# A change to a kernel

A Trainium2 kernel in raw Bass. Each change is traced through the code before it is run; then its result is given, and at the end why.

## The inputs

From the reference program:

~~~python
kernel_name = 'mk_metaformer_d1_conv_nhwc128_74a292'
~~~

The reference program's inputs, by name, type and shape:

~~~text
x: float32 [1, 384, 384, 128]
L0_conv_mask: float32 [1, 384, 384]
L0_conv_ln_g: float32 [128]
L0_conv_ln_b: float32 [128]
L0_conv_Wl: float32 [128, 128]
L0_conv_bl: float32 [128]
L0_conv_Wr: float32 [128, 128]
L0_conv_br: float32 [128]
L0_conv_Wgl: float32 [128, 128]
L0_conv_bgl: float32 [128]
L0_conv_Wgr: float32 [128, 128]
L0_conv_bgr: float32 [128]
L0_conv_cg: float32 [128]
L0_conv_cb: float32 [128]
L0_conv_Wo: float32 [128, 128]
L0_conv_bo: float32 [128]
L0_conv_Wg: float32 [128, 128]
L0_conv_bg: float32 [128]
L0_ffn_gate_w: float32 [64, 128]
L0_ffn_gate_b: float32 [64]
L0_ffn_weight1: float32 [64, 129, 512]
L0_ffn_weight2: float32 [64, 513, 128]
~~~

## The kernel

This version passes the check below. Parts that the changes do not touch are left out, as marked.

~~~python
import concourse.bass as bass
from concourse import mybir
from contextlib import ExitStack
F32 = mybir.dt.float32
F32R = mybir.dt.float32r
U32 = mybir.dt.uint32
ALU = mybir.AluOpType
ACT = mybir.ActivationFunctionType
AX = mybir.AxisListType
N = 384
C = 128
E, H, O, K = 64, 512, 128, 8
P = 128
T = N // P
TOKENS = N * N
HC = H // P
CW = 8
CG = C // CW
IB = 16
NB = N // IB
CONV_EPS1, CONV_EPS2 = 1e-6, 1e-5
LN_EPS = 1e-5
HALF = N // 2
GROUP = 4
# ... lines 25 to 30 left out
def after(eng, sem, count):
    if isinstance(count, int) and count <= 0:
        return
    eng.wait_ge(sem, count)
# ... lines 35 to 41 left out
    def number(self, more=0, each=1):
        return self.q * (self.body * each) + (self.k * each + more)
    def group(self, size, more=0):
        return self.q * (self.body // size) + (self.k // size + more)
    def exists(self):
        return not isinstance(self.q, int) or 0 <= self.number() < self.count
def steps(eng, step, count, body, lead, first=1, more=0):
    for n in range(-lead, first * body):
        step(Step(n // body, n % body, body, count))
    whole = count // body
    with eng.Fori(first, whole - 1) as q:
        for k in range(body):
            step(Step(q, k, body, count))
    for n in range((whole - 1) * body, (whole + 1) * body + more):
        step(Step(n // body, n % body, body, count))
def mk_metaformer(nc, x, mask, ln_g, ln_b, Wl, bl, Wr, br, Wgl, bgl, Wgr, bgr, cg, cb, Wo, bo, Wg, bg,
                  gate_w, gate_b, weight1, weight2, out):
    sides_d = nc.dram_tensor("sides_scratch", [2, CG, T, P, NB, IB * CW], F32).ap()
    prod_d = nc.dram_tensor("product_scratch", [C, N, N], F32).ap()
    xn_d = nc.dram_tensor("normal_scratch", [HALF, P, 2, T, C], F32).ap()
    x_rows = x.rearrange("a i (t p) c -> (a i) p t c", t=T)
    out_rows = out.rearrange("a i (t p) c -> (a i) p t c", t=T)
    out_tokens = out.rearrange("a i j c -> (a i j) c")
    def tensors(stack):
        def sb(name, shape, dt=F32):
            return stack.enter_context(nc.sbuf_tensor(name, shape, dt))
        def pb(name, shape, dt=F32):
            return stack.enter_context(nc.psum_tensor(name, shape, dt))
        def sem(name):
            return stack.enter_context(nc.semaphore(name))
        return sb, pb, sem
    with ExitStack() as keep:
# ... lines 74 to 80 stand in the diff
        with ExitStack() as early:
            sb, _, _ = tensors(early)
            w_hi = sb("w_hi", [C, 4 * C], F32R)
            w_lo = sb("w_lo", [C, 4 * C], F32R)
            mask_T = sb("mask_T", [P, T, N])
            prepare(nc, tensors, ident, w_hi, w_lo, wg_c, wo_c, bo_bc, gate_wT, gate_b2, mask_T,
# ... lines 87 to 102 stand in the diff
    column = "(c o) -> c o"
    with ExitStack() as stack:
        sb, pb, sem = tensors(stack)
# ... lines 106 to 116 left out
        ones = sb("ones", [P, P])
# ... lines 118 to 121 left out
        wop = sb("wop", [C, C])
# ... lines 123 to 125 left out
        ps_o = pb("ps_o", [P, C])
# ... lines 127 to 139 left out
        block = stack.enter_context(nc.Block())
# ... lines 141 to 159 left out
        def _(pool):
            pool.memset(ident[:], 0.0).then_inc(ident_done, 1)
            pool.wait_ge(ident_done, 1)
            pool.affine_select(out=ident[:], in_=ident[:], compare_op=ALU.not_equal, fill=1.0,
                               base=0, pattern=[[-1, P]], channel_multiplier=1).then_inc(ident_done, 1)
        @block.vector
        def _(dve):
# ... lines 167 to 172 left out
            dve.tensor_scalar(cb_wide[:], ones[:], cb_col[:], None, ALU.mult)
            dve.tensor_scalar(wp[:], w_all[:], g_col[:], None, ALU.mult)
            dve.tensor_scalar(wop[:], wo_raw[:], cg_col[:], None, ALU.mult).then_inc(folded, 1)
# ... lines 176 to 182 stand in the diff
            dve.tensor_copy(w_hi[:], wc[:, 0:4 * C]).then_inc(vec, 1)
            dve.wait_ge(vec, 3)
            dve.tensor_tensor(w_lo[:], wc[:, 0:4 * C], w_hi[:].bitcast(F32), ALU.subtract)
# ... lines 186 to 191 left out
        def _(pe):
# ... lines 193 to 254 left out
def half_variance(pool, st, s):
    pool.tensor_tensor(s[:, 1], st[:, :, 1], st[:, :, 4], ALU.subtract)
    pool.tensor_tensor(s[:, 2], st[:, :, 2], st[:, :, 5], ALU.add)
    pool.drain()
    pool.tensor_tensor(s[:, 0], s[:, 1], s[:, 1], ALU.mult)
    pool.tensor_scalar(s[:, 2], s[:, 2], 4.0 / C, 4 * LN_EPS, ALU.mult, ALU.add)
    pool.drain()
    pool.tensor_tensor(s[:, 1], s[:, 2], s[:, 0], ALU.add)
    pool.drain()
def project(nc, tensors, x_rows, sides_d, xn_d, ident, w_hi, w_lo, mask_T):
    U = IB
    AHEAD_STATS, AHEAD_NORM, AHEAD_T, AHEAD_SPLIT = 8, 3, 2, 1
    with ExitStack() as stack:
        sb, pb, sem = tensors(stack)
        xin = sb("xin", [P, U, T * C])
        st = sb("st", [P, U, T, 6])
# ... lines 271 to 275 left out
        gates = sb("gates", [P, 2 * T, 2 * C])
        stage = sb("stage", [P, 2, T, 2, CG, IB // 2, CW, 2])
# ... lines 278 to 291 left out
        gated = sem("p1_gated")
        stored = [sem(f"p1_stored{n}") for n in range(2)]
        block = stack.enter_context(nc.Block())
# ... lines 295 to 302 left out
            def store(b, buf, piece):
                t, side = divmod(piece, 2)
                if piece == 0:
                    sp.wait_ge(gated, (b + 1) * IB * T)
                sp.dma_start(sides_d[side, :, t, :, bass.ds(b, 1), :].rearrange("g p b n -> p g (b n)"),
                             stage[:, buf, t, side].rearrange("p g i c z -> p g (i c z)")).then_inc(stored[buf], 16)
# ... lines 309 to 368 left out
            def step(row):
                if (row + AHEAD_SPLIT).exists():
                    split(row + AHEAD_SPLIT)
                if row.exists():
                    gate(row)
                if (row + AHEAD_STATS).exists():
                    stats(row + AHEAD_STATS)
# ... lines 376 to 395 left out
            def step(row):
                if (row + AHEAD_STATS).exists() and row.k % 2 == 0:
                    scales(row + AHEAD_STATS)
# ... lines 399 to 422 left out
            def step(row):
                if row.exists():
                    projections(row, (0,))
                if (row + AHEAD_T).exists():
                    transposes(row + AHEAD_T)
                if row.exists():
                    projections(row, (1, 2))
            steps(pe, step, N, U, AHEAD_T)
        @block.scalar
        def _(act):
# ... lines 433 to 454 left out
            def step(row):
                if (row + AHEAD_SPLIT).exists():
                    upper(row + AHEAD_SPLIT)
                if (row + AHEAD_NORM).exists():
                    normalise(row + AHEAD_NORM)
# ... lines 460 to 483 stand in the diff
        def _(sp):
            def load(g, buf):
                for piece in range(2 * T):
                    side, t = divmod(piece, T)
                    after(sp, lo_done, (g - 1) * (2 * CW) + 2 * piece + 2 * min(piece, 1))
                    sp.dma_start(raw[:, buf, side, t].rearrange("p i c z -> p (i c z)"),
                                 sides_d[side, bass.ds(g, 1), t].rearrange("g p b n -> p (g b n)")
                                 ).then_inc(loaded[buf], 16)
            load(0, 0)
            load(1, 1)
            with sp.Fori(1, CG // 2) as gg:
                for buf in range(2):
                    load(gg * 2 + buf, buf)
# ... lines 497 to 501 left out
        def _(act):
            def upper(ch):
# ... lines 504 to 506 left out
                    after(act, loaded[1], (g + 1) // 2 * (16 * 2 * T))
# ... lines 508 to 520 stand in the diff
                if (ch + 1).exists():
# ... lines 522 to 529 stand in the diff
        @block.vector
        def _(dve):
            def lower(ch):
                for side in range(2):
                    dve.wait_ge(hi_done, ch.number(side + 1, 2))
                    if side == 0:
                        after(dve, summed, ch.number(-RT, RT))
                    dve.tensor_tensor(lo[ch.k % U][:, side].rearrange("p t (i z) -> p (t i) z", z=2), part(ch, side),
# ... lines 538 to 555 stand in the diff
                if not ch.exists():
# ... lines 557 to 564 stand in the diff
                        pe.matmul(ps[k * RT + r][:], hi[k][:, 0, t, at], hi[k][:, 1, t, :],
                                  start=(t == 0), stop=False)
                        pe.matmul(ps[k * RT + r][:], hi[k][:, 0, t, at], lo[k][:, 1, t, :],
                                  start=False, stop=False)
                        last = pe.matmul(ps[k * RT + r][:], lo[k][:, 0, t, at], hi[k][:, 1, t, :],
# ... lines 570 to 596 stand in the diff
        logits = sb("logits", [P, 2, GT])
        top_v = sb("top_v", [P, 2, K])
        top_i = sb("top_i", [P, 2, K], U32)
# ... lines 600 to 611 stand in the diff
        w1_in = sem("p3_w1")
        xn_in = [sem(f"p3_xn_in{n}") for n in range(XN)]
        scales_done = sem("p3_scales")
# ... lines 615 to 621 stand in the diff
        l_done = sem("p3_l")
        xcp_done = sem("p3_xcp")
# ... lines 624 to 630 stand in the diff
        exp_done = sem("p3_exp")
# ... lines 632 to 634 left out
        block = stack.enter_context(nc.Block())
        def slot(step):
            return step.k // BATCH % 2
# ... lines 638 to 656 stand in the diff
            def store(pair):
                k = pair.k
                sp.wait_ge(x1_done, pair.number(2, 2))
                sp.dma_start(out_pairs[bass.ds(pair.number(), 1)].rearrange("n p h t c -> p (n h t) c"),
                             x1[:, k].rearrange("p h (t c) -> p (h t) c", t=T)).then_inc(stored[k], 16)
            def load_normal(pair):
                after(sp, xT_done, pair.number(2 - 2 * XN, 2))
                sp.dma_start(xn[:, pair.k % XN].rearrange("p h t c -> p (h t c)"),
                             xn_d[bass.ds(pair.number(), 1)].rearrange("n p h t c -> p (n h t c)")
                             ).then_inc(xn_in[pair.k % XN], 16)
            def step(pair):
                if (pair + LOAD_XN).exists():
                    load_normal(pair + LOAD_XN)
                if (pair + LOAD).exists():
# ... lines 671 to 678 stand in the diff
                        sp.dma_start(w1_a[:, g], first_layer(weight1, g)).then_inc(w1_in, 16)
            steps(sp, step, HALF, U, LOAD, first=2)
            sp.wait_ge(w1_in, 16 * (GR // 2))
            for k in range(U):
# ... lines 683 to 696 stand in the diff
                pool.wait_ge(scales_done, seen.group(BATCH, 3))
                after(pool, x1T_done, pair.number(2 - 2 * X1N, 2))
                at = slice(columns(seen, 1, 0).start, columns(seen, 1, 1).stop)
                pool.tensor_tensor(x1n[:, pair.k % X1N].rearrange("p h t c -> p (h t) c"),
                                   x1[:, pair.k].rearrange("p h (t c) -> p (h t) c", c=C),
                                   small[:, slot(seen), 3, at].rearrange("p (n o) -> p n o", o=1)
                                   .broadcast_to([P, 2 * T, C]), ALU.mult).then_inc(x1n_done, 1)
# ... lines 704 to 718 stand in the diff
                better_root(pool, s[:, 3], s[:, 1], s[:, 0], s[:, 2]).then_inc(scales_done, 1)
                pool.drain()
            def keep_found(pair):
                g, place = pair.group(GROUP), pair.k // GROUP
                pool.wait_ge(top_found, pair.group(GROUP, 1))
                pool.tensor_copy(cand_v[:, bass.ds(g, 1), :].rearrange("p g k -> p (g k)"),
                                 top_v[:, place, :]).then_inc(kept, 1)
                pool.wait_ge(place_done, pair.group(GROUP, 1))
                pool.tensor_copy(cand_i[:, bass.ds(g, 1), :].rearrange("p g k -> p (g k)"),
                                 top_i[:, place, :]).then_inc(kept, 1)
            def step(pair):
                if (pair - ADD).exists():
                    for h in range(2):
                        residual(pair - ADD, h)
                if (pair - NORM1).exists():
                    x1_normalise(pair - NORM1)
                ended = pair - EXPS
                if ended.exists() and ended.k % GROUP == GROUP - 1:
                    keep_found(ended)
                first = pair - pair.k % BATCH
                if isinstance(pair.q, int) and pair.number() >= HALF + RECORD:
                    if pair.number() < HALF + RECORD + 2:
                        (variances, scales)[pair.number() - (HALF + RECORD)](pair)
                elif pair.k % BATCH < 2 and ((first - 1 + PRODUCT).exists() or (first - (RECORD + BATCH)).exists()):
                    (variances, scales)[pair.k % BATCH](pair)
            steps(pool, step, HALF, U, PRODUCT, first=2, more=8)
        @block.tensor
        def _(pe):
            def tokens(pair, h):
                pe.wait_ge(xn_in[pair.k % XN], pair.group(XN, 1) * 16)
                after(pe, xcp_done, pair.number(h, 2))
# ... lines 750 to 762 stand in the diff
                for t in range(T):
                    last = pe.matmul(ps_g[:, t * C:(t + 1) * C], xnT[pair.k % 2 * 2 + h][:, t * P:(t + 1) * P], wg_c[:],
# ... lines 765 to 773 stand in the diff
# ... lines 774 to 778 left out
                elif pair.number() == LATE:
                    after(pe, x1cp_done, pair.number(0, 2))
                    if h:
                        pe.wait_ge(xcp_done, 2 * HALF)
# ... lines 783 to 794 left out
# ... lines 795 to 809 stand in the diff
            def tokens(pair, h):
                act.wait_ge(xT_done, pair.number(h + 1, 2))
                after(act, g_done, pair.number(h - 3, 2))
                act.activation(xnT[pair.k % 2 * 2 + h][:], ps_x[:], ACT.Copy).then_inc(xcp_done, 1)
            def gate(pair, h):
# ... lines 815 to 820 stand in the diff
                bank = ps_x if late(pair) and h else ps_t
                act.activation(x1T[pair.k % 2 * 2 + h][:], bank[:], ACT.Copy).then_inc(x1cp_done, 1)
            def expert_logits(pair):
                unit, place = pair.k % GROUP, pair.k // GROUP
# ... lines 825 to 828 left out
                act.activation(logits[:, place, unit * N:(unit + 1) * N], ps_l[:],
                               ACT.Identity, bias=gate_b2[:]).then_inc(log_done, 1)
            def exponentials(pair):
                g, place = pair.group(GROUP), pair.k // GROUP
                act.wait_ge(neg_done, pair.group(GROUP, 1))
                act.wait_ge(place_done, pair.group(GROUP, 1))
                act.activation(logits[:, place, :], logits[:, place, :], ACT.Exp, bias=neg_max[:, place:place + 1],
                               accum_out=exp_sum[:, bass.ds(g, 1)]).then_inc(exp_done, 1)
# ... lines 837 to 843 stand in the diff
                    expert_logits(pair - LOGITS)
# ... lines 845 to 851 stand in the diff
            dve.wait_ge(st_set, 1)
# ... lines 853 to 881 stand in the diff
                dve.wait_ge(log_done, pair.number(1))
                after(dve, exp_done, pair.group(GROUP, -1))
                after(dve, kept, pair.group(GROUP, -1) * 2)
                dve.memset(neg_max[:, place:place + 1], 0.0)
                dve.max(top_v[:, place, :], logits[:, place, :]).then_inc(top_found, 1)
                dve.wait_ge(top_found, pair.group(GROUP, 1))
                dve.tensor_scalar(neg_max[:, place:place + 1], top_v[:, place, 0:1], -1.0, None,
                                  ALU.mult).then_inc(neg_done, 1)
            def places(pair):
# ... lines 891 to 913 stand in the diff
    SW = E // NW
    AHEAD2 = 2
    NC2 = 2 * NG * K
    with ExitStack() as stack:
        sb, pb, sem = tensors(stack)
# ... lines 919 to 924 left out
        place = sb("place", [E, NC2])
# ... lines 926 to 929 left out
        first = sb("first", [E, K])
        found = sb("found", [E, K])
        later = sb("later", [E, K])
        idx = sb("idx", [E, K])
# ... lines 934 to 938 left out
        topv = sb("topv", [E, K])
        xg = sb("xg", [E, K, C])
        xgn = sb("xgn", [E, K, C])
        junk = xgn[:].rearrange("e k c -> e (k c)")[:, 0:NC2]
        st = sb("st4", [E, K, 6])
        mean_var = sb("mean_var", [E, K, 2])
        half = sb("half4", [E, K])
# ... lines 946 to 962 stand in the diff
# ... lines 963 to 965 left out
        ps_p = pb("ps4_p", [C, E])
# ... lines 967 to 969 left out
        ps_oe = pb("ps4_oe", [E, O])
        ps_i = pb("ps4_i", [E, K * E])
        ps_r = [pb(f"ps4_r{n}", [E, 4 * C]) for n in range(2)]
# ... lines 973 to 976 left out
        pool_s = sem("p4_pool")
# ... lines 978 to 987 left out
        pT_s = sem("p4_pT")
# ... lines 989 to 1000 left out
        ibc_s = sem("p4_ibc")
        sel_s = sem("p4_sel")
# ... lines 1003 to 1006 left out
        block = stack.enter_context(nc.Block())
# ... lines 1008 to 1010 left out
        def _(sp):
# ... lines 1012 to 1022 left out
            for g in range(GR // 2):
                sp.dma_start(w1_b[:, g], first_layer(weight1, GR // 2 + g)).then_inc(w1_in[g], 16)
# ... lines 1025 to 1029 left out
        @block.gpsimd
        def _(pool):
# ... lines 1032 to 1040 stand in the diff
            pool.memset(b1[:], 0.0)
# ... lines 1042 to 1059 left out
        def _(dve):
            count = [0]
            def link(ins):
                count[0] += 1
                ins.then_inc(v, 1)
                dve.wait_ge(v, count[0])
# ... lines 1066 to 1104 left out
            dve.tensor_scalar(var_e[:], mean_var[:, :, 1], LN_EPS, None, ALU.add).then_inc(var_s, 1)
            dve.wait_ge(rstd_s, 1)
            link(dve.scalar_tensor_tensor(nbias[:], mean_var[:, :, 0], -1.0, rstd[:], ALU.mult, ALU.mult))
            for k in range(K):
                last = dve.tensor_scalar(xgn[:, k, :], xg[:, k, :], rstd[:, k:k + 1], nbias[:, k:k + 1],
                                         ALU.mult, ALU.add)
# ... lines 1111 to 1119 stand in the diff
            ins.then_inc(pooled_s, 1)
            dve.wait_ge(zeroed, 1)
            dve.wait_ge(pT_s, 1)
            for w in range(NW):
                last = dve.tensor_copy(spread[:, 0, w * SW::NW * SW + 1], ps_p[:, w::NW])
# ... lines 1125 to 1141 stand in the diff
            dve.wait_ge(l1_s, GR)
            dve.wait_ge(b_in, 32 * NW)
            dve.tensor_tensor(h_pre[:], ps_h[:], b1[:], ALU.add).then_inc(pre_s, 1)
# ... lines 1145 to 1148 left out
            last.then_inc(hTc_s, 1)
# ... lines 1150 to 1156 stand in the diff
                                         xg[:, 4 * n:4 * n + 4, :], ALU.add)
            last.then_inc(final_s, 1)
        @block.scalar
        def _(act):
            act.wait_ge(max_s, 1)
            act.activation(eg[:], mv[:].rearrange("e h g k -> e (h g) k")[:, :, 0], ACT.Exp,
                           bias=negm[:]).then_inc(exp_s, 1)
            act.activation(topv[:], v8[:], ACT.Exp, bias=negm[:]).then_inc(exp_s, 1)
            act.wait_ge(pre_s, 1)
            act.activation(h_pre[:], h_pre[:], ACT.Gelu).then_inc(gelu_s, 1)
        @block.tensor
# ... lines 1168 to 1174 stand in the diff
                pe.matmul(ps_h[rows, :], spread[:, 1, 0:EW], spread[:, 1, 0:H], start=True, stop=False)
            for w in range(NW):
# ... lines 1177 to 1183 stand in the diff
                    pe.wait_ge(w1_in[g - GR // 2], 16)
                w1 = places1[g]
                for x in range(EG):
                    e = g * EG + x
                    rows = slice(e % NW * EW, e % NW * EW + SW)
# ... lines 1189 to 1196 left out
            for g in range(GR):
                pe.wait_ge(w2_in[g], 16)
                for f in range(g * EG, (g + 1) * EG, NW):
                    for c in range(HC):
                        for e in range(f, f + NW):
                            w2 = places2[g][:, e % EG].rearrange("p (c o) -> p c o", c=HC)
                            rows = slice(e % NW * EW, e % NW * EW + SW)
# ... lines 1204 to 1207 left out
            pe.wait_ge(zeroed, 1)
# ... lines 1209 to 1215 stand in the diff
        'L0_conv_br', 'L0_conv_Wgl', 'L0_conv_bgl', 'L0_conv_Wgr', 'L0_conv_bgr', 'L0_conv_cg', 'L0_conv_cb',
# ... lines 1217 to 1236 left out
~~~

## The check

Each version is built for the chip and then run in the instruction-level simulator with its race detector on. The run must end, and the outputs must be finite and agree with the reference within bounds. A version can fail by a data race, a semaphore race, a deadlock, NaN or inf, wrong values, a read of memory that it has not written, or a refusal by the build. The simulator fills memory that was never written with NaN and refuses most reads of bytes that still belong to an earlier tile.

## Change 1, to the kernel above

~~~diff
--- before.py
+++ after.py
@@ -74,7 +74,7 @@
         sb, _, _ = tensors(keep)
         ident = sb("ident", [P, P])
         wg_c = sb("wg_c", [C, C])
-        wo_c = sb("wo_c", [C, C])
+        wo_c = sb("wo_c", [C, C + 1])
         bo_bc = sb("bo_bc", [P, C])
         gate_wT = sb("gate_wT", [C, E])
         gate_b2 = sb("gate_b2", [P, 1])
@@ -87,16 +87,17 @@
                     mask, ln_g, ln_b, (Wl, Wr, Wgl, Wgr, Wg), (bl, br, bgl, bgr, bg), cg, cb, Wo, bo,
                     gate_w, gate_b)
             project(nc, tensors, x_rows, sides_d, xn_d, ident, w_hi, w_lo, mask_T)
-        multiply(nc, tensors, sides_d, prod_d)
         sb, _, _ = tensors(keep)
+        squares_T = sb("squares_T", [P, T, N])
+        multiply(nc, tensors, sides_d, prod_d, ident, squares_T)
         cand_v = sb("cand_v", [P, NG, K])
         cand_i = sb("cand_i", [P, NG, K])
         exp_sum = sb("exp_sum", [P, NG])
         w1_a = sb("w1_a", [P, GR // 2, EG, H])
-        finish_rows(nc, tensors, x_rows, out_rows, prod_d, xn_d, ident, wg_c, wo_c, bo_bc, gate_wT, gate_b2,
+        finish_rows(nc, tensors, x_rows, out_rows, prod_d, xn_d, squares_T, ident, wg_c, wo_c, bo_bc, gate_wT, gate_b2,
                     cand_v, cand_i, exp_sum, w1_a, weight1)
-        experts(nc, tensors, out_tokens, ident, cand_v, cand_i, exp_sum, w1_a, weight1,
-                weight2)
+        experts(nc, tensors, out_tokens, ident, cand_v, cand_i, exp_sum, w1_a, squares_T,
+                weight1, weight2)
 def prepare(nc, tensors, ident, w_hi, w_lo, wg_c, wo_c, bo_bc, gate_wT, gate_b2, mask_T,
             mask, ln_g, ln_b, weights, biases, cg, cb, Wo, bo, gate_w, gate_b):
     NW = 5 * C
@@ -176,7 +177,8 @@
             dve.wait_ge(pe_done, 1)
             dve.scalar_tensor_tensor(wc[:, 0:4 * C], ps_a[:], 1.0 / C, wp[:, 0:4 * C], ALU.mult, ALU.add)
             dve.scalar_tensor_tensor(wg_c[:], ps_b[:], 1.0 / C, wp[:, 4 * C:], ALU.mult, ALU.add)
-            dve.scalar_tensor_tensor(wo_c[:], ps_o[:], 1.0 / C, wop[:], ALU.mult, ALU.add)
+            dve.memset(wo_c[:, C:C + 1], 2.0 / C)
+            dve.scalar_tensor_tensor(wo_c[:, 0:C], ps_o[:], 1.0 / C, wop[:], ALU.mult, ALU.add)
             dve.tensor_scalar(bo_bc[:], ps_bo[:], 0.5, None, ALU.mult)
             dve.tensor_scalar(gw_T[:], ps_g[:], 2.0, None, ALU.mult).then_inc(vec, 1)
             dve.wait_ge(vec, 2)
@@ -460,24 +462,31 @@
                 if row.exists():
                     sigmoids(row)
             steps(act, step, N, U, AHEAD_NORM)
-def multiply(nc, tensors, sides_d, prod_d):
+def multiply(nc, tensors, sides_d, prod_d, ident, squares_T):
     RT = N // P
     U = 2
-    DEEP = 3
-    BODY = U * DEEP
+    DEEP = 2
+    BODY = 4
     with ExitStack() as stack:
         sb, pb, sem = tensors(stack)
         raw = sb("raw", [P, 2, 2, T, N // 2, CW, 2])
         hi = [sb(f"hi{n}", [P, 2, T, N], F32R) for n in range(U)]
         lo = [sb(f"lo{n}", [P, 2, T, N], F32R) for n in range(U)]
         prod = sb("prod", [P, DEEP, RT, N])
+        pivot = squares_T
+        square = sb("square", [P, RT, N])
+        squares = sb("squares", [P, RT, N])
         ps = [pb(f"ps_p{n}", [P, N]) for n in range(U * RT)]
         loaded = [sem(f"p2_loaded{n}") for n in range(2)]
         hi_done = sem("p2_hi")
         lo_done = sem("p2_lo")
         summed = sem("p2_summed")
-        copied_a = sem("p2_copied_a")
-        copied_v = sem("p2_copied_v")
+        pivot_set = sem("p2_pivot")
+        copied = sem("p2_copied")
+        squared = sem("p2_squared")
+        cleared = sem("p2_cleared")
+        added = sem("p2_added")
+        turned = sem("p2_turned")
         stored = [sem(f"p2_stored{n}") for n in range(DEEP)]
         block = stack.enter_context(nc.Block())
         @block.sync
@@ -508,13 +517,11 @@
                 after(act, summed, ch.number(-RT, RT))
                 for side in range(2):
                     act.activation(hi[ch.k % U][:, side].rearrange("p t (i z) -> p (t i) z", z=2), part(ch, side), ACT.Copy).then_inc(hi_done, 1)
-            def copy(ch):
-                act.wait_ge(summed, ch.number(1, RT))
-                after(act, stored[ch.k % DEEP], ch.group(DEEP) * 16)
-                act.activation(prod[:, ch.k % DEEP, 0, :], ps[ch.k % U * RT][:], ACT.Copy).then_inc(copied_a, 1)
+            def squares_of(ch):
+                after(act, added, ch.number())
+                act.activation(square[:], prod[:, ch.k % DEEP], ACT.Square).then_inc(squared, 1)
             def store(ch):
-                act.wait_ge(copied_a, ch.number(1))
-                act.wait_ge(copied_v, ch.number(1))
+                act.wait_ge(copied, ch.number(1))
                 act.dma_start(prod_d[bass.ds(ch.number(), 1)].rearrange("c (r p) j -> p (c r) j", p=P),
                               prod[:, ch.k % DEEP]).then_inc(stored[ch.k % DEEP], 16)
             def step(ch):
@@ -522,8 +529,7 @@
                     upper(ch + 1)
                 if (ch - 1).exists():
                     store(ch - 1)
-                if ch.exists():
-                    copy(ch)
+                    squares_of(ch - 1)
             steps(act, step, C, BODY, 1, first=2)
             for n in range(DEEP):
                 act.wait_ge(stored[n], 16 * len(range(n, C, DEEP)))
@@ -538,18 +544,38 @@
                                       hi[ch.k % U][:, side].bitcast(F32).rearrange("p t (i z) -> p (t i) z", z=2),
                                       ALU.subtract).then_inc(lo_done, 1)
             def copy(ch):
-                for r in range(1, RT):
+                for r in range(RT):
                     dve.wait_ge(summed, ch.number(r + 1, RT))
-                    if r == 1:
+                    if isinstance(ch.q, int) and ch.number() == 0:
+                        dve.tensor_copy(pivot[:, r, :], ps[r][:]).then_inc(pivot_set, 1)
+                        dve.wait_ge(pivot_set, r + 1)
+                    if r == 0:
                         after(dve, stored[ch.k % DEEP], ch.group(DEEP) * 16)
-                    last = dve.tensor_copy(prod[:, ch.k % DEEP, r, :], ps[ch.k % U * RT + r][:])
-                last.then_inc(copied_v, 1)
+                        after(dve, squared, ch.number(1 - DEEP))
+                    last = dve.tensor_tensor(prod[:, ch.k % DEEP, r, :], ps[ch.k % U * RT + r][:], pivot[:, r, :],
+                                             ALU.subtract)
+                last.then_inc(copied, 1)
             def step(ch):
                 if (ch + 1).exists():
                     lower(ch + 1)
                 if ch.exists():
                     copy(ch)
             steps(dve, step, C, BODY, 1, first=2)
+            for r in range(RT):
+                dve.wait_ge(turned, r + 1)
+                dve.tensor_scalar(squares_T[:, :, r * P:(r + 1) * P], ps[r][:].rearrange("p (t i) -> p t i", t=T),
+                                  4.0 / C, 4 * LN_EPS, ALU.mult, ALU.add)
+        @block.gpsimd
+        def _(pool):
+            pool.memset(squares[:], 0.0).then_inc(cleared, 1)
+            pool.wait_ge(cleared, 1)
+            def step(ch):
+                if not ch.exists():
+                    return
+                pool.wait_ge(squared, ch.number(1))
+                pool.tensor_tensor(squares[:], squares[:], square[:], ALU.add).then_inc(added, 1)
+                pool.drain()
+            steps(pool, step, C, BODY, 0, first=2)
         @block.tensor
         def _(pe):
             def step(ch):
@@ -557,8 +583,7 @@
                     return
                 k = ch.k % U
                 pe.wait_ge(lo_done, ch.number(2, 2))
-                after(pe, copied_a, ch.number(1 - U))
-                after(pe, copied_v, ch.number(1 - U))
+                after(pe, copied, ch.number(1 - U))
                 for r in range(RT):
                     at = slice(r * P, (r + 1) * P)
                     for t in range(T):
@@ -570,27 +595,38 @@
                                          start=False, stop=(t == T - 1))
                     last.then_inc(summed, 1)
             steps(pe, step, C, BODY, 0, first=2)
-def finish_rows(nc, tensors, x_rows, out_rows, prod_d, xn_d, ident, wg_c, wo_c, bo_bc, gate_wT, gate_b2,
+            pe.wait_ge(copied, C)
+            pe.wait_ge(added, C)
+            for r in range(RT):
+                for t in range(T):
+                    last = pe.transpose(ps[r][:, t * P:(t + 1) * P], squares[:, r, t * P:(t + 1) * P], ident[:])
+                last.then_inc(turned, 1)
+def finish_rows(nc, tensors, x_rows, out_rows, prod_d, xn_d, squares_T, ident, wg_c, wo_c, bo_bc, gate_wT, gate_b2,
                 cand_v, cand_i, exp_sum, w1_a, weight1):
     U = 2 * GROUP
-    LOAD, PRODUCT, LOAD_X, TURN, WEIGH = 8, 7, 4, 2, 1
+    LOAD, PRODUCT, LOAD_X, TURN, WEIGH = 8, 7, 1, 2, 1
     ADD, RECORD, NORM1, TURN1, LOGITS, SEARCH, PLACES, EXPS = 1, 2, 8, 10, 11, 12, 13, 14
     BATCH = 4
-    XN, LOAD_XN = 4, 5
+    XN, LOAD_XN = 4, 4
+    STORE = 2
     X1N = 4
+    PR = 2
+    XR = 4
+    CY = C + 1
     x_pairs = x_rows.rearrange("(n h) p t c -> n p h t c", h=2)
     out_pairs = out_rows.rearrange("(n h) p t c -> n p h t c", h=2)
     prod_pairs = prod_d.rearrange("c (n h) j -> n c h j", h=2)
     with ExitStack() as stack:
         sb, pb, sem = tensors(stack)
-        prodT = [sb(f"prodT{n}", [C, 2, N]) for n in range(U)]
-        xin = sb("x3", [P, U, 2, T * C])
+        prodT = [sb(f"prodT{n}", [C, 2, N]) for n in range(PR)]
+        y_all = sb("y3", [P, U, 2, T * CY])
+        xin = sb("x3", [P, XR, 2, T * C])
         xn = sb("xn3", [P, XN, 2, T, C])
         xnT = [sb(f"xnT{n}", [C, N]) for n in range(4)]
         gates = sb("gates3", [P, 2, 2, T * C])
         branch = sb("branch", [P, 2, 2, T * C])
         x1 = sb("x1", [P, U, 2, T * C])
-        st = sb("st3", [P, 2, 2, BATCH, 2, T, 6])
+        st = sb("st3", [P, 2, BATCH, 2, T, 6])
         small = sb("small3", [P, 2, 4, 2 * BATCH * 2 * T])
         x1n = sb("x1n", [P, X1N, 2, T, C])
         x1T = [sb(f"x1T{n}", [C, N]) for n in range(4)]
@@ -600,12 +636,11 @@
         neg_max = sb("neg_max", [P, 2])
         ps_x = pb("ps3_x", [C, N])
         ps_g = pb("ps3_g", [P, N])
-        ps_o = [pb(f"ps3_o{n}", [P, N]) for n in range(2)]
-        ps_y = [pb(f"ps3_y{n}", [P, N]) for n in range(2)]
+        ps_y = [pb(f"ps3_y{n}", [P, T * CY]) for n in range(4)]
         ps_t = pb("ps3_t", [C, N])
         ps_l = pb("ps3_l", [P, N])
-        prod_in = [sem(f"p3_prod_in{n}") for n in range(U)]
-        x_in = [sem(f"p3_x_in{n}") for n in range(U)]
+        prod_in = [sem(f"p3_prod_in{n}") for n in range(PR)]
+        x_in = [sem(f"p3_x_in{n}") for n in range(XR)]
         stored = [sem(f"p3_stored{n}") for n in range(U)]
         kept = sem("p3_kept")
         st_set = sem("p3_st")
@@ -615,7 +650,6 @@
         x1_done = sem("p3_x1")
         x1n_done = sem("p3_x1n")
         xT_done = sem("p3_xT")
-        oT_done = sem("p3_oT")
         g_done = sem("p3_g")
         y_done = sem("p3_y")
         x1T_done = sem("p3_x1T")
@@ -624,7 +658,8 @@
         gate_done = sem("p3_gate")
         x1cp_done = sem("p3_x1cp")
         log_done = sem("p3_log")
-        o_stats = sem("p3_ostats")
+        y_kept = sem("p3_ykept")
+        one_set = sem("p3_one")
         x1_stats = sem("p3_x1stats")
         bias_done = sem("p3_bias")
         gated = sem("p3_gated")
@@ -638,19 +673,21 @@
         LATE = HALF - TURN - TURN1
         def late(pair):
             return isinstance(pair.q, int) and pair.number() >= LATE
+        def held(pair):
+            return (pair.k + 1) % U
         def columns(step, kind, h):
             at = ((kind * BATCH + step.k % BATCH) * 2 + h) * T
             return slice(at, at + T)
         @block.sync
         def _(sp):
             def load(pair):
-                k = pair.k
-                after(sp, y_done, pair.number(2 - 2 * U, 2))
+                k = pair.k % PR
+                after(sp, y_done, pair.number(2 - 2 * PR, 2))
                 sp.dma_start(prodT[k][:], prod_pairs[bass.ds(pair.number(), 1)].rearrange("n c h j -> c (n h) j")
                              ).then_inc(prod_in[k], 16)
             def load_x(pair):
-                k = pair.k
-                after(sp, x1_done, pair.number(2 - 2 * U, 2))
+                k = pair.k % XR
+                after(sp, x1_done, pair.number(2 - 2 * XR, 2))
                 sp.dma_start(xin[:, k].rearrange("p h (t c) -> p (h t) c", t=T),
                              x_pairs[bass.ds(pair.number(), 1)].rearrange("n p h t c -> p (n h t) c")
                              ).then_inc(x_in[k], 16)
@@ -671,8 +708,8 @@
                     load(pair + LOAD)
                 if (pair + LOAD_X).exists():
                     load_x(pair + LOAD_X)
-                if (pair - ADD).exists():
-                    store(pair - ADD)
+                if (pair - STORE).exists():
+                    store(pair - STORE)
                 if isinstance(pair.q, int) and HALF - 8 <= pair.number() < HALF - 8 + GR:
                     g, odd = divmod(pair.number() - (HALF - 8), 2)
                     if not odd:
@@ -683,14 +720,15 @@
                 sp.wait_ge(stored[k], 16 * (HALF // U))
         @block.gpsimd
         def _(pool):
+            ones_set = [0]
             def residual(pair, h):
                 k = pair.k
                 pool.wait_ge(gated, pair.number(h + 1, 2))
                 if h == 0:
-                    pool.wait_ge(x_in[k], pair.group(U, 1) * 16)
+                    pool.wait_ge(x_in[k % XR], pair.group(XR, 1) * 16)
                     after(pool, stored[k], pair.group(U) * 16)
                     after(pool, x1n_done, pair.number(1 - U))
-                pool.tensor_tensor(x1[:, k, h, :], branch[:, k % 2, h, :], xin[:, k, h, :],
+                pool.tensor_tensor(x1[:, k, h, :], branch[:, k % 2, h, :], xin[:, k % XR, h, :],
                                    ALU.add).then_inc(x1_done, 1)
             def x1_normalise(pair):
                 seen = pair + RECORD
@@ -704,15 +742,37 @@
             def variances(step):
                 last = step - 1
                 if (last + PRODUCT).exists():
-                    pool.wait_ge(o_stats, (last + PRODUCT).number(2, 2))
+                    pool.wait_ge(y_kept, (last + PRODUCT).number(2, 2))
                 elif (last + (PRODUCT + 1 - BATCH)).exists():
-                    pool.wait_ge(o_stats, 2 * HALF)
+                    pool.wait_ge(y_kept, 2 * HALF)
                 if (last - RECORD).exists():
                     pool.wait_ge(x1_stats, (last - RECORD).number(2, 2))
                 elif (last - (RECORD + BATCH - 1)).exists():
                     pool.wait_ge(x1_stats, 2 * HALF)
                 s = small[:, slot(last)]
-                half_variance(pool, st[:, slot(last)].rearrange("p a u h t s -> p (a u h t) s"), s)
+                half = BATCH * 2 * T
+                half_variance(pool, st[:, slot(last)].rearrange("p u h t s -> p (u h t) s"), s[:, :, half:2 * half])
+                newest = last + PRODUCT
+                oldest = newest - (BATCH - 1)
+                skip, some = 0, BATCH
+                if isinstance(step.q, int):
+                    skip = min(max(0, -oldest.number()), BATCH)
+                    some = min(max(0, HALF - oldest.number()), BATCH)
+                    if some - skip < BATCH:
+                        pool.memset(s[:, 1, 0:half], 1.0).then_inc(one_set, 1)
+                        ones_set[0] += 1
+                        pool.wait_ge(one_set, ones_set[0])
+                if some > skip:
+                    rows = 2 * (some - skip)
+                    first = held(oldest) + skip
+                    means = y_all[:, first:first + some - skip].rearrange("p u h (t c) -> p (u h t) c", t=T)[:, :, C]
+                    at = slice(skip * 2 * T, some * 2 * T)
+                    pool.tensor_tensor(s[:, 0, at], means, means, ALU.mult)
+                    pool.drain()
+                    pool.tensor_tensor(s[:, 1, at].rearrange("p (r t) -> p r t", t=T),
+                                       squares_T[:, :, bass.ds((oldest + skip).number(0, 2), rows)].rearrange("p t r -> p r t"),
+                                       s[:, 0, at].rearrange("p (r t) -> p r t", t=T), ALU.subtract)
+                    pool.drain()
                 first_root(pool, s[:, 3], s[:, 1], s[:, 0])
             def scales(step):
                 s = small[:, slot(step - 2)]
@@ -750,13 +810,6 @@
                 for t in range(T):
                     last = pe.transpose(ps_x[:, t * P:(t + 1) * P], xn[:, pair.k % XN, h, t, :], ident[:])
                 last.then_inc(xT_done, 1)
-            def product(pair, h):
-                if h == 0:
-                    pe.wait_ge(prod_in[pair.k], pair.group(U, 1) * 16)
-                after(pe, o_stats, pair.number(h - 1, 2))
-                for t in range(T):
-                    last = pe.transpose(ps_o[h][:, t * C:(t + 1) * C], prodT[pair.k][:, h, t * P:(t + 1) * P], ident[:])
-                last.then_inc(oT_done, 1)
             def gate(pair, h):
                 pe.wait_ge(xcp_done, pair.number(h + 1, 2))
                 after(pe, gate_done, pair.number(h, 2))
@@ -765,9 +818,12 @@
                                      start=True, stop=True)
                 last.then_inc(g_done, 1)
             def outward(pair, h):
-                after(pe, gated, pair.number(h - 1, 2))
+                if h == 0:
+                    pe.wait_ge(prod_in[pair.k % PR], pair.group(PR, 1) * 16)
+                after(pe, y_kept, pair.number(h - 3, 2))
                 for t in range(T):
-                    last = pe.matmul(ps_y[h][:, t * C:(t + 1) * C], prodT[pair.k][:, h, t * P:(t + 1) * P], wo_c[:],
+                    last = pe.matmul(ps_y[pair.k % 2 * 2 + h][:, t * CY:(t + 1) * CY],
+                                     prodT[pair.k % PR][:, h, t * P:(t + 1) * P], wo_c[:],
                                      start=True, stop=True)
                 last.then_inc(y_done, 1)
             def tokens1(pair, h):
@@ -795,15 +851,12 @@
             def step(pair):
                 turn, weigh, back = pair + TURN, pair + WEIGH, pair - TURN1
                 for h in range(2):
-                    for stage, at in ((gate, weigh), (tokens, turn), (product, pair + PRODUCT),
+                    for stage, at in ((gate, weigh), (tokens, turn), (outward, pair + PRODUCT),
                                       (tokens1, back)):
                         if at.exists():
                             stage(at, h)
                     if h == 0 and (pair - LOGITS).exists():
                         expert_logits(pair - LOGITS)
-                if weigh.exists():
-                    for h in range(2):
-                        outward(weigh, h)
             steps(pe, step, HALF, U, PRODUCT, first=2, more=8)
         @block.scalar
         def _(act):
@@ -815,6 +868,10 @@
                 act.wait_ge(g_done, pair.number(h + 1, 2))
                 after(act, gated, pair.number(h - 3, 2))
                 act.activation(gates[:, pair.k % 2, h, :], ps_g[:], ACT.Tanh, scale=0.5).then_inc(gate_done, 1)
+            def keep_outward(pair, h):
+                act.wait_ge(y_done, pair.number(h + 1, 2))
+                after(act, gated, pair.number(h + 1 - 2 * U, 2))
+                act.activation(y_all[:, held(pair), h, :], ps_y[pair.k % 2 * 2 + h][:], ACT.Copy).then_inc(y_kept, 1)
             def tokens1(pair, h):
                 act.wait_ge(x1T_done, pair.number(h + 1, 2))
                 after(act, l_done, pair.number(-1))
@@ -837,7 +894,7 @@
             def step(pair):
                 turn, weigh, back = pair + TURN, pair + WEIGH, pair - TURN1
                 for h in range(2):
-                    for stage, at in ((gate, weigh), (tokens, turn), (tokens1, back)):
+                    for stage, at in ((gate, weigh), (tokens, turn), (keep_outward, pair + PRODUCT), (tokens1, back)):
                         if at.exists():
                             stage(at, h)
                 if (pair - LOGITS).exists():
@@ -845,7 +902,7 @@
                 ended = pair - EXPS
                 if ended.exists() and ended.k % GROUP == GROUP - 1:
                     exponentials(ended)
-            steps(act, step, HALF, U, TURN, first=2, more=8)
+            steps(act, step, HALF, U, PRODUCT, first=2, more=8)
         @block.vector
         def _(dve):
             dve.memset(st[:], 0.0).then_inc(st_set, 1)
@@ -853,29 +910,26 @@
             def x1_records(pair, h):
                 dve.wait_ge(x1_done, pair.number(h + 1, 2))
                 for t in range(T):
-                    last = dve.bn_stats(st[:, slot(pair + RECORD), 1, (pair + RECORD).k % BATCH, h, t, :], x1[:, pair.k, h, t * C:(t + 1) * C])
+                    last = dve.bn_stats(st[:, slot(pair + RECORD), (pair + RECORD).k % BATCH, h, t, :], x1[:, pair.k, h, t * C:(t + 1) * C])
                 last.then_inc(x1_stats, 1)
-            def product_records(pair, h):
-                dve.wait_ge(oT_done, pair.number(h + 1, 2))
-                for t in range(T):
-                    last = dve.bn_stats(st[:, slot(pair - PRODUCT), 0, (pair - PRODUCT).k % BATCH, h, t, :], ps_o[h][:, t * C:(t + 1) * C])
-                last.then_inc(o_stats, 1)
             def bias(pair, h):
                 seen = pair - PRODUCT
                 s = small[:, slot(seen), 3, columns(seen, 0, h)]
-                dve.wait_ge(y_done, pair.number(h + 1, 2))
+                dve.wait_ge(y_kept, pair.number(h + 1, 2))
                 if h == 0:
                     dve.wait_ge(scales_done, seen.group(BATCH, 3))
-                y = ps_y[h]
+                y = y_all[:, held(pair), h]
                 for t in range(T):
-                    last = dve.scalar_tensor_tensor(y[:, t * C:(t + 1) * C], y[:, t * C:(t + 1) * C],
+                    last = dve.scalar_tensor_tensor(y[:, t * CY:t * CY + C], y[:, t * CY:t * CY + C],
                                                     s[:, t:t + 1], bo_bc[:], ALU.mult, ALU.add)
                 last.then_inc(bias_done, 1)
             def apply_gate(pair, h):
                 dve.wait_ge(gate_done, pair.number(h + 1, 2))
                 dve.wait_ge(bias_done, pair.number(h + 1, 2))
                 after(dve, x1_done, pair.number(h - 3, 2))
-                dve.scalar_tensor_tensor(branch[:, pair.k % 2, h, :], gates[:, pair.k % 2, h, :], 1.0, ps_y[h][:],
+                dve.scalar_tensor_tensor(branch[:, pair.k % 2, h, :].rearrange("p (t c) -> p t c", t=T),
+                                         gates[:, pair.k % 2, h, :].rearrange("p (t c) -> p t c", t=T), 1.0,
+                                         y_all[:, held(pair), h].rearrange("p (t c) -> p t c", t=T)[:, :, 0:C],
                                          ALU.add, ALU.mult).then_inc(gated, 1)
             def largest(pair):
                 place = pair.k // GROUP
@@ -891,23 +945,20 @@
                 place = pair.k // GROUP
                 dve.max_index(top_i[:, place, :], top_v[:, place, :], logits[:, place, :]).then_inc(place_done, 1)
             def step(pair):
-                if (pair + PRODUCT).exists() or (pair - RECORD).exists():
+                if (pair - RECORD).exists():
                     after(dve, scales_done, pair.group(BATCH, 1))
                 for stage, at in ((bias, pair), (apply_gate, pair), (x1_records, pair - RECORD)):
                     if at.exists():
                         for h in range(2):
                             stage(at, h)
-                if (pair + PRODUCT).exists():
-                    for h in range(2):
-                        product_records(pair + PRODUCT, h)
                 ended = pair - SEARCH
                 if ended.exists() and ended.k % GROUP == GROUP - 1:
                     largest(ended)
                 ended = pair - PLACES
                 if ended.exists() and ended.k % GROUP == GROUP - 1:
                     places(ended)
-            steps(dve, step, HALF, U, PRODUCT, first=2, more=8)
-def experts(nc, tensors, out_tokens, ident, cand_v, cand_i, exp_sum, w1_a, weight1,
+            steps(dve, step, HALF, U, 0, first=2, more=8)
+def experts(nc, tensors, out_tokens, ident, cand_v, cand_i, exp_sum, w1_a, squares_T, weight1,
             weight2):
     EW = 32
     NW = P // EW
@@ -946,17 +997,17 @@
         var_e = sb("var_e", [E, K])
         rstd = sb("rstd", [E, K])
         nbias = sb("nbias", [E, K])
-        pooled = sb("pooled", [E, C])
+        spare = squares_T[0:E].rearrange("e t n -> e (t n)")
+        pooled = spare[:, K * E + O + 2 * E:K * E + O + 2 * E + C]
         b1 = sb("b1", [P, H])
         b2 = sb("b2", [P, O])
         h_pre = b1
         out_w = b2
         spot = sb("spot", [P, E])
-        out_e = sb("out_e", [E, O])
+        out_e = spare[:, K * E:K * E + O]
         diag = place[:, 0:K * E].rearrange("e (k a) -> e k a", k=K)
-        idx_bc = sb("idx_bc", [E, K, E])
-        ones = sb("ones4", [E, E])
-        lower = sb("lower", [E, E])
+        idx_bc = spare[:, 0:K * E].rearrange("e (k a) -> e k a", k=K)
+        lower, ones = (spare[:, at:at + E] for at in (K * E + O, K * E + O + E))
         sel = [old[:].rearrange("e h g k -> e (h g k)")[:, 0:K * E].rearrange("e (k a) -> e k a", k=K)
                for old in (mv, mi)]
         sel_t = diag
@@ -1032,9 +1083,9 @@
             pool.iota(place[:], pattern=[[1, NC2]], base=0, channel_multiplier=0,
                       allow_small_or_imprecise_dtypes=True).then_inc(placed, 1)
             pool.memset(half[:], -0.5)
-            pool.memset(ones[:], 1.0).then_inc(pool_s, 1)
+            pool.memset(ones, 1.0).then_inc(pool_s, 1)
             pool.wait_ge(pool_s, 1)
-            pool.affine_select(out=lower[:], in_=ones[:], compare_op=ALU.is_gt, fill=0.0, base=0,
+            pool.affine_select(out=lower, in_=ones, compare_op=ALU.is_gt, fill=0.0, base=0,
                                pattern=[[-1, E]], channel_multiplier=1).then_inc(pool_s, 1)
             pool.tensor_copy(spot[:].rearrange("p (a w) -> p a w", w=NW),
                              ident[:].rearrange("p (w a) -> p a w", w=NW)[:, 0:E // NW, :])
@@ -1111,9 +1162,9 @@
             link(last)
             for k in range(K):
                 if k == 0:
-                    ins = dve.tensor_scalar(pooled[:], xgn[:, k, :], topv[:, k:k + 1], None, ALU.mult)
+                    ins = dve.tensor_scalar(pooled, xgn[:, k, :], topv[:, k:k + 1], None, ALU.mult)
                 else:
-                    ins = dve.scalar_tensor_tensor(pooled[:], xgn[:, k, :], topv[:, k:k + 1], pooled[:],
+                    ins = dve.scalar_tensor_tensor(pooled, xgn[:, k, :], topv[:, k:k + 1], pooled,
                                                    ALU.mult, ALU.add)
                 if k < K - 1:
                     link(ins)
@@ -1125,17 +1176,17 @@
             last.then_inc(pTc_s, 1)
             dve.wait_ge(ibc_s, 1)
             dve.wait_ge(pool_s, 2)
-            link(dve.tensor_copy(idx_bc[:], ps_i[:].rearrange("e (k a) -> e k a", k=K)))
+            link(dve.tensor_copy(idx_bc, ps_i[:].rearrange("e (k a) -> e k a", k=K)))
             for k in range(K):
                 if k == 0:
-                    link(dve.tensor_scalar(sel[0], idx_bc[:], idx[:, k:k + 1], topv[:, k:k + 1],
+                    link(dve.tensor_scalar(sel[0], idx_bc, idx[:, k:k + 1], topv[:, k:k + 1],
                                            ALU.is_equal, ALU.mult))
                 else:
-                    link(dve.tensor_scalar(sel_t, idx_bc[:], idx[:, k:k + 1], topv[:, k:k + 1],
+                    link(dve.tensor_scalar(sel_t, idx_bc, idx[:, k:k + 1], topv[:, k:k + 1],
                                            ALU.is_equal, ALU.mult))
                     link(dve.tensor_tensor(sel[k % 2], sel[(k - 1) % 2], sel_t, ALU.add))
             for k in range(K):
-                link(dve.scalar_tensor_tensor(junk[:, 0:E], idx_bc[:, k, :], idx[:, k:k + 1], lower[:],
+                link(dve.scalar_tensor_tensor(junk[:, 0:E], idx_bc[:, k, :], idx[:, k:k + 1], lower,
                                               ALU.is_equal, ALU.mult, accum_out=dup[:, k:k + 1]))
             link(dve.scalar_tensor_tensor(idx_s[:], dup[:], float(TOKENS), idx[:], ALU.mult, ALU.add))
             dve.tensor_copy(idx_su[:], idx_s[:]).then_inc(scat_i, 1)
@@ -1150,7 +1201,7 @@
             dve.wait_ge(l2_s, 1)
             dve.tensor_tensor(out_w[:], ps_ow[:], b2[:], ALU.add).then_inc(wide_s, 1)
             dve.wait_ge(order_s, 1)
-            dve.tensor_copy(out_e[:], ps_oe[:]).then_inc(sel_s, 1)
+            dve.tensor_copy(out_e, ps_oe[:]).then_inc(sel_s, 1)
             dve.wait_ge(add_s, 1)
             for n in range(2):
                 last = dve.tensor_tensor(xgn[:, 4 * n:4 * n + 4, :], ps_r[n][:].rearrange("e (k c) -> e k c", k=4),
@@ -1168,7 +1219,7 @@
         def _(pe):
             pe.wait_ge(pool_s, 2)
             pe.wait_ge(diag_s, 1)
-            pe.matmul(ps_i[:], ones[:], place[:, 0:K * E], start=True, stop=True).then_inc(ibc_s, 1)
+            pe.matmul(ps_i[:], ones, place[:, 0:K * E], start=True, stop=True).then_inc(ibc_s, 1)
             pe.wait_ge(zeroed, 1)
             for w in range(NW):
                 rows = slice(w * EW, (w + 1) * EW)
@@ -1177,7 +1228,7 @@
                 rows = slice(w * EW, (w + 1) * EW)
                 pe.matmul(ps_ow[rows, :], spread[:, 1, 0:EW], spread[:, 1, 0:O], start=True, stop=False)
             pe.wait_ge(pooled_s, 1)
-            pe.transpose(ps_p[:], pooled[:], ident[0:E, 0:E]).then_inc(pT_s, 1)
+            pe.transpose(ps_p[:], pooled, ident[0:E, 0:E]).then_inc(pT_s, 1)
             pe.wait_ge(pTc_s, 1)
             for g in range(GR):
                 if g >= GR // 2:
@@ -1209,7 +1260,7 @@
             pe.matmul(ps_oe[:], spot[:], out_w[:], start=True, stop=True).then_inc(order_s, 1)
             pe.wait_ge(sel_s, 1)
             for k in range(K):
-                last = pe.matmul(ps_r[k // 4][:, k % 4 * C:(k % 4 + 1) * C], sel[(K - 1) % 2][:, k, :], out_e[:],
+                last = pe.matmul(ps_r[k // 4][:, k % 4 * C:(k % 4 + 1) * C], sel[(K - 1) % 2][:, k, :], out_e,
                                  start=True, stop=True)
             last.then_inc(add_s, 1)
 _INS = ['x', 'L0_conv_mask', 'L0_conv_ln_g', 'L0_conv_ln_b', 'L0_conv_Wl', 'L0_conv_bl', 'L0_conv_Wr',
~~~

### Trace

1. The diff, hunk by hunk.
- Top level: `wo_c` becomes [C, C+1]; `squares_T` [P, T, N] joins `keep` before `multiply`.
- `prepare`: memset of `wo_c[:, C:C+1]`, fold into columns 0:C.
- `multiply`: DEEP 2, BODY 4; `square`, `squares`, pivot; semaphores `pivot_set`, `copied`, `squared`, `cleared`, `added`, `turned`; ACT squares, DVE subtracts, Pool sums, PE transposes the sums.
- `finish_rows`: `prodT` 2 slots, `y_all` 8, `xin` 4, `st` without its kind axis, `ps_y` four banks of 387 columns, `ps_o` gone; `oT_done` and `o_stats` gone, `y_kept` and `one_set` new; store lags by 2.
- Pool `variances`: waits `y_kept`, takes product variance from `y_all` and `squares_T`.
- PE, ACT, DVE: `product` and `product_records` removed, `outward` moved to pair+7, `keep_outward` added; DVE lead 7 becomes 0.
- `experts`: `pooled`, `out_e`, `idx_bc`, `ones`, `lower` become views of `squares_T`.

2. Space. In `multiply`: raw 147456, hi 18432, lo 18432, prod 9216, square 4608, squares 4608, making 202752. Keep holds 512+512+516+512+256+4 = 2312, plus `squares_T` 4608. The total is 209672 against about 208 KiB, so it fits, with about 3,100 bytes left. In `finish_rows`: prodT 6144, y_all 24768, xin 12288, xn 12288, xnT 6144, gates 6144, branch 6144, x1 24576, st 1152, small 1536, x1n 12288, x1T 6144, logits 12288, small ones 136, making 132040. Keep, assuming NG = 48 and 32 experts in `w1_a`, adds 6920+3264+65536 = 75720. The total is 207760, which fits. PSUM: 1+1+4+1+1 = 8 banks, and 387·4 = 1548 bytes lies within 2048.

3. Does `prod` reuse its slot safely at DEEP 2? `copy(ch)` waits `stored[ch.k % 2]` at `ch.group(2)*16` and `squared` at ch-1. Slot 0 at ch=2 needs the store and square of ch 0: 16 and 1. At ch=127 these are 63·16 and 126. Closed by `after(dve, squared, ch.number(1 - DEEP))`.

4. Could `multiply` deadlock? ACT step ch does `upper(ch+1)` (needs summed 3ch), then store and square of ch-1. DVE copy(ch) needs the square of ch-2, issued in ACT step ch-1, which needs `added` ch-2 from Pool. Every dependence points to an earlier channel. The last ACT trip has ch=128 and stores 127. `square` is rewritten only after `added` reaches ch. No cycle.

5. Pivot and transposes. For channel 0, DVE copies `ps[r]` to `pivot`, waits `pivot_set` r+1, then reads it. This covers the same-engine read-after-write that the Trainium skill's VectorE page warns about. At the end PE waits `copied` 128 and `added` 128, transposes into `ps[r]`, and DVE waits `turned` r+1 before overwriting `squares_T`, so no pivot reader remains. DVE reads bank r while PE writes bank r+1. Each `tensor_tensor` there has one PSUM input. Pool touches only SBUF.

6. Arithmetic. A per-token pivot leaves variance unchanged, and the centred `wo_c` should cancel it. Column C gives 2·mean, its square 4·mean²; `squares_T` holds 4/C·Σ² + 4·eps. The difference is 4(var+eps), the scale `half_variance` produces. Row index 2n+h and column t·P+p agree between `squares_T` and `prodT`. Values close.

7. `ps_y` and `y_all` slots. `outward` waits `y_kept` ≥ 2n+h-3, the copy that freed bank n%2·2+h. `keep_outward` waits `gated` ≥ 2(n-8)+h+1. Pool's read of the means precedes `scales_done`, which `bias` waits for before `gated`, so reuse after eight pairs is ordered. `load` waits `y_done` 2n-2, pair n-2. `xin` waits `x1_done` 2n-6, pair n-4. Closed.

8. Pool `variances`, first trip. Step -7 has k=1 and first=-8, and -8-1+7=-2 does not exist. Step -4 has k=4, and -4-1+7=2 exists, so `variances` runs with last=-5. Newest is 2, oldest -1, skip 1, some 4; held(oldest)=0, first=1, where pair 0 lives. `s[:, 1]` is memset to 1.0 and waited for. The indices are right. At step 188, oldest=191 and some=1; at 193, some=0. Closed too.

9. Which wait orders the `st` read in that trip? `half_variance(pool, st[:, slot(last)]...)` runs unconditionally and reads `st[:, :, 1]`, `st[:, :, 4]` and the others. Their only writer by then is `dve.memset(st[:], 0.0).then_inc(st_set, 1)`, in this same block. At step -4 the waits are `pool.wait_ge(y_kept, 6)`, then `(last - RECORD)` = -6 does not exist and `(last - (RECORD+BATCH-1))` = -9 does not either, so there is no `x1_stats` wait. Formerly the wait was on `o_stats` ≥ 6, incremented by DVE after `dve.wait_ge(st_set, 1)`; that carried the memset's completion to Pool.

10. Does `y_kept` carry it transitively? `y_kept` comes from ACT after `y_done`; the `gated` wait for pairs 0 to 2 has counts 1-16 and up, all negative, so `after` skips it. `y_done` comes from PE after `prod_in`; its `y_kept` waits concern ACT alone. `prod_in` comes from sp DMAs, waiting at most on `y_done`. Up to ACT step -5, gate and tokens stages do not exist, since pair+1 and pair+2 are negative. No DVE increment enters the chain.

11. Does Pool meet DVE elsewhere before step -4? `residual`, `x1_normalise` and `keep_found` do not exist for negative pairs. The Pool body is printed whole between the hunks and contains no `st_set` wait; only DVE waits for that semaphore. The Trainium skill's overview says engines run in parallel and synchronise only through semaphores. So the DVE write of `st` and the Pool read of `st` are unordered. Step 0 (last=-1) has the same gap for the other slot; step 4 is the first to wait for `x1_stats`. The memset would normally finish long before the loads land, so values would likely stay right, but a race detector needs an ordering.

12. Remaining: `experts` views use columns 0:512, 512:640, 640:704, 704:768 and 768:896 of 1152, all disjoint. `squares_T` had its last reader in the previous phase. Store at lag 2 waits for `x1_done` of its own pair. No other fault stands out.

13. Ranking: phases one and two hold. The fault met first is in `finish_rows`: Pool's `half_variance` reads `st` at step -4 with nothing ordering it after DVE's memset. It is absent from every schedule's semaphores. The forecast is a data race.

Verdict before the run: it fails with a data race (chance of passing: 7 in 100).

### Result

The version failed with a data race.

~~~text
RaceCondition: Single-core race (core 0)
READ(st3) without proper synchronization with prior op WRITE(st3) which is DVE instruction #3355, but this READ is only synchronized with DVE instructions through #3354.
Prior Instruction I-10122 : DVE Memset out=[dt.float32@st3_set:[[288, 128], [1, 288]]] mode=Const constant=0  update:S[p3_st]++1
Current Instruction I-6717 :  PL TensorTensor wait:S[p3_ykept]>=6 out=[dt.float32@small3_set+72:[[384, 128], [1, 24]]] in=[dt.float32@st3_set+1:[[288, 128], [6, 24]], dt.float32@st3_set+4:[[288, 128], [6, 24]]] op=AluOpType.subtract 
~~~

## Trying a fix

Steps 9 to 11 found this. I-10122 is the DVE memset, which increments `p3_st`; I-6717 is the first subtract of `half_variance`, whose only wait is `p3_ykept` >= 6. Moving that wait off `o_stats` removed the ordering. Pool must wait for `st_set` once, before either slot is read.

~~~diff
--- before.py
+++ after.py
@@ -722,4 +722,5 @@
         def _(pool):
             ones_set = [0]
+            pool.wait_ge(st_set, 1)
             def residual(pair, h):
                 k = pair.k
~~~

The wait stands at the head of the Pool stream, so the reads at steps -4 and 0 both follow the memset. DVE issues that memset before any wait on Pool, so no cycle arises and no count or space changes. Later rewrites of `st` wait for `scales_done` 1, 2 and 3, after the Pool reads. The remaining risk is a fault hidden behind the first, in the `y_all` variances, the late pairs or the views in `experts`; recounting those found none. Chance of passing: 86 in 100.

The patched version passed the check.

The run bears out that ordering Pool after the memset removes the race; the patched version was not run on a chip. The patch cures the fault. One wait at the head of the Pool block covers the first read of both slots, and it keeps the whole change. The printed code shows no other place to mend.

## Why change 1 failed

`variances` calls `half_variance` on every call, also while no `x1` records exist, so the one-time clearing of `st` must be complete on another engine first. The Trainium skill's overview states that engines run in parallel and synchronise only through semaphores. Before the change, DVE itself incremented `o_stats` after its own `st_set` wait, and so carried the clearing to Pool.

The chip has no ordering here either. Harm there is unclear (not run): Pool waits for loads and matmuls first, but nothing orders those after the memset. A stale read would reach only scale columns whose records belong to pairs that do not exist.

The trace in hindsight. The decisive work is in steps 9 to 11, whose conclusions the message confirms.

Step 10 holds: the `gated` counts for pairs 0 to 2, n·2+h+1-16, are -15 to -10, so `after` skips them. Step 9 has two wrong numbers: with `last` -5 and RECORD 2, `last - RECORD` is -7, not -6, and `last - (RECORD + BATCH - 1)` is -10, not -9; neither pair exists, so its conclusion stands. Step 8 is wrong in "at 193, some=0": pair 193 runs `scales`; `variances` runs at 192 and 194, and `some` is 0 at both. Step 4 is wrong in that the last ACT trip has ch=128: `steps` runs on to 131, and 128 is the last trip that does work. Its sentence "Every dependence points to an earlier channel" is too wide: Pool's add of a channel waits for `squared` of that same channel, and the DVE copy for `summed` of its own. Those waits point to an earlier stage of the same channel, so they close no cycle.

Step 2 assumed NG and the expert count, and took the usable limit from a skill page; the message shows that the build succeeded. Deadlock freedom (4) and slot reuse (3, 7) are borne out in the simulator by the patched version, which adds only one wait.

To carry over. When a block that fed a semaphore is removed and its waiter moves to another engine's semaphore, list what the old wait also ordered, such as a one-time memset by the old engine, and check the first lead-in trip.
